# Local-attention softmax: causal and window mask folded into the max-subtraction matmuls, the high-half query spread moved from VectorE to ScalarE, and GpSimd diagonals built in two partition halves

A Trainium2 kernel in raw Bass, reviewed for correctness before it was run.

## The reference

~~~python
import numpy as np
import jax
import jax.numpy as jnp
def _softmax(x, axis=-1):
    return jax.nn.softmax(x, axis=axis)
def _gelu(x):
    return jax.nn.gelu(x, approximate=True)
def _silu(x):
    return jax.nn.silu(x)
def _sigmoid(x):
    return jax.nn.sigmoid(x)
def _layernorm(x, axis=-1, eps=1e-05):
    m = jnp.mean(x, axis=axis, keepdims=True)
    v = jnp.var(x, axis=axis, keepdims=True)
    return (x - m) / jnp.sqrt(v + eps)
def _scatter_add(tgt, idx, src, axis=0):
    return tgt.at[idx].add(src)
def _segment_sum(src, seg, n):
    return jax.ops.segment_sum(src, seg, n)
kernel_name = 'mk_seq_postln_d1_jaxref_r4_eec7fc'
def setup_inputs(seed: int=0):
    np.random.seed(seed)
    _w = jnp.asarray
    def _L0_attn_setup():
        import jax, jax.numpy as jnp
        import numpy as np
        B, T, C = (2, 512, 256)
        N_HEAD = 16
        HEAD_DIM = C // N_HEAD
        ATTN_MODE = 'local'
        LOCAL_ATTN_CTX = 64
        def build_mask(n, attn_mode, local_attn_ctx):
            i = jnp.arange(n)[:, None]
            j = jnp.arange(n)[None, :]
            causal = j <= i
            if attn_mode == 'all':
                return causal
            if attn_mode == 'local':
                return causal & (j >= i - local_attn_ctx)
            if attn_mode == 'strided':
                return causal & (j % local_attn_ctx == 0)
            raise ValueError(attn_mode)
        key = jax.random.key(seed)
        k1, k2, k3 = jax.random.split(key, 3)
        s = 0.02
        return {'x': jax.random.normal(k1, (B, T, C), dtype=jnp.float32), 'W_attn': jax.random.normal(k2, (C, 3 * C), dtype=jnp.float32) * s, 'b_attn': jnp.zeros((3 * C,), dtype=jnp.float32), 'W_proj': jax.random.normal(k3, (C, C), dtype=jnp.float32) * s, 'b_proj': jnp.zeros((C,), dtype=jnp.float32)}
    _L0_attn_in = _L0_attn_setup()
    def _L0_ffn_setup():
        import jax, jax.numpy as jnp
        import numpy as np
        LN_EPS = 1e-12
        key = jax.random.key(seed)
        ks = jax.random.split(key, 8)
        B, S, H, I, E = (4, 512, 256, 1024, 8)
        sH = 1.0 / np.sqrt(H)
        sI = 1.0 / np.sqrt(I)
        return {'hidden_states': jax.random.normal(ks[0], (B, S, H), dtype=jnp.float32), 'Wr': jax.random.uniform(ks[1], (E, H), jnp.float32, -sH, sH), 'W1': jax.random.uniform(ks[2], (E, H, I), jnp.float32, -sH, sH), 'b1': jax.random.uniform(ks[3], (E, I), jnp.float32, -sH, sH), 'Wo': jax.random.uniform(ks[4], (I, H), jnp.float32, -sI, sI), 'bo': jax.random.uniform(ks[5], (H,), jnp.float32, -sI, sI), 'gamma': jnp.ones((H,), jnp.float32), 'beta': jnp.zeros((H,), jnp.float32)}
    _L0_ffn_in = _L0_ffn_setup()
    _d = {'L0_attn_x': _L0_attn_in['x'], 'L0_attn_W_attn': _L0_attn_in['W_attn'], 'L0_attn_b_attn': _L0_attn_in['b_attn'], 'L0_attn_W_proj': _L0_attn_in['W_proj'], 'L0_attn_b_proj': _L0_attn_in['b_proj'], 'L0_ffn_Wr': _L0_ffn_in['Wr'], 'L0_ffn_W1': _L0_ffn_in['W1'], 'L0_ffn_b1': _L0_ffn_in['b1'], 'L0_ffn_Wo': _L0_ffn_in['Wo'], 'L0_ffn_bo': _L0_ffn_in['bo'], 'L0_ffn_gamma': _L0_ffn_in['gamma'], 'L0_ffn_beta': _L0_ffn_in['beta']}
    _x0 = _d['L0_attn_x']
    _d['L0_attn_x'] = jax.random.normal(jax.random.fold_in(jax.random.key(seed), 1), (2, 2048, 256), dtype=_x0.dtype)
    del _x0
    return _d
def reference(L0_attn_x, L0_attn_W_attn, L0_attn_b_attn, L0_attn_W_proj, L0_attn_b_proj, L0_ffn_Wr, L0_ffn_W1, L0_ffn_b1, L0_ffn_Wo, L0_ffn_bo, L0_ffn_gamma, L0_ffn_beta):
    def _L0_attn_ref(x, W_attn, b_attn, W_proj, b_proj):
        import jax, jax.numpy as jnp
        import numpy as np
        B, T, C = (2, 512, 256)
        N_HEAD = 16
        HEAD_DIM = C // N_HEAD
        ATTN_MODE = 'local'
        LOCAL_ATTN_CTX = 64
        def build_mask(n, attn_mode, local_attn_ctx):
            i = jnp.arange(n)[:, None]
            j = jnp.arange(n)[None, :]
            causal = j <= i
            if attn_mode == 'all':
                return causal
            if attn_mode == 'local':
                return causal & (j >= i - local_attn_ctx)
            if attn_mode == 'strided':
                return causal & (j % local_attn_ctx == 0)
            raise ValueError(attn_mode)
        b, t, c = x.shape
        qkv = x @ W_attn + b_attn
        q, k, v = jnp.split(qkv, 3, axis=-1)
        def heads(a):
            return a.reshape(b, t, N_HEAD, HEAD_DIM).transpose(0, 2, 1, 3)
        q, k, v = (heads(q), heads(k), heads(v))
        scale = 1.0 / np.sqrt(HEAD_DIM)
        scores = jnp.einsum('bhtd,bhsd->bhts', q, k) * scale
        mask = build_mask(t, ATTN_MODE, LOCAL_ATTN_CTX)
        scores = jnp.where(mask[None, None], scores, -jnp.inf)
        attn = jax.nn.softmax(scores, axis=-1)
        out = jnp.einsum('bhts,bhsd->bhtd', attn, v)
        out = out.transpose(0, 2, 1, 3).reshape(b, t, c)
        return out @ W_proj + b_proj
    def _L0_ffn_ref(hidden_states, Wr, W1, b1, Wo, bo, gamma, beta):
        import jax, jax.numpy as jnp
        import numpy as np
        LN_EPS = 1e-12
        B, S, H = hidden_states.shape
        E = Wr.shape[0]
        x = hidden_states.reshape(-1, H)
        router_logits = x @ Wr.T
        expert_idx = jnp.argmax(jax.nn.softmax(router_logits, axis=-1), axis=-1)
        inter = jnp.zeros((x.shape[0], W1.shape[2]), dtype=x.dtype)
        for e in range(E):
            mask = (expert_idx == e)[:, None].astype(x.dtype)
            inter = inter + mask * jax.nn.gelu(x @ W1[e] + b1[e], approximate=False)
        y = inter @ Wo + bo + x
        mu = jnp.mean(y, axis=-1, keepdims=True)
        var = jnp.mean(jnp.square(y - mu), axis=-1, keepdims=True)
        out = (y - mu) * jax.lax.rsqrt(var + LN_EPS) * gamma + beta
        return out.reshape(B, S, H)
    x = L0_attn_x
    x = _layernorm(x + _L0_attn_ref(x, L0_attn_W_attn, L0_attn_b_attn, L0_attn_W_proj, L0_attn_b_proj), axis=-1)
    x = _layernorm(x + _L0_ffn_ref(x, L0_ffn_Wr, L0_ffn_W1, L0_ffn_b1, L0_ffn_Wo, L0_ffn_bo, L0_ffn_gamma, L0_ffn_beta), axis=-1)
    return x
_drawn_inputs = setup_inputs
def setup_inputs(seed=0):
    import zlib
    import numpy as np
    out = dict(_drawn_inputs(seed))
    spreads = {'L0_attn_b_attn': (0.0, 0.1),
     'L0_attn_b_proj': (0.0, 0.1),
     'L0_ffn_gamma': (1.0, 0.2),
     'L0_ffn_beta': (0.0, 0.1)}
    factors = {'L0_attn_W_attn': 3.177, 'L0_ffn_b1': 8.0, 'L0_ffn_bo': 5.907}
    for name, (base, spread) in spreads.items():
        noise = np.random.default_rng([zlib.crc32(name.encode()), seed]).standard_normal(out[name].shape)
        drawn = base * np.exp(spread * noise) if base else spread * noise
        out[name] = jnp.asarray(drawn.astype(out[name].dtype))
    for name, factor in factors.items():
        out[name] = (out[name] * factor).astype(out[name].dtype)
    return out
~~~

## The kernel before

This version passed the check below.

Parts that the change does not touch are left out, as marked.

~~~python
import concourse.bass as bass
from concourse import mybir
from contextlib import ExitStack
def attention_then_routed_ffn(
    nc: bass.Bass,
    x: bass.AP,
    w_attn: bass.AP,
    b_attn: bass.AP,
    w_proj: bass.AP,
    b_proj: bass.AP,
    w_router: bass.AP,
    w1: bass.AP,
    b1: bass.AP,
    w_out: bass.AP,
    b_out: bass.AP,
    gamma: bass.AP,
    beta: bass.AP,
    out: bass.AP,
):
    f32, f16, bf16 = mybir.dt.float32, mybir.dt.float16, mybir.dt.bfloat16
    i32, u32 = mybir.dt.int32, mybir.dt.uint32
    ALU = mybir.AluOpType
    ACT = mybir.ActivationFunctionType
    AX = mybir.AxisListType
    P = 128
    B, T, C = x.shape
    E, _, I = w1.shape
    N = B * T
    HEADS = 16
    HD = C // HEADS
    BLK = 64
    SCALE = float(HD) ** -0.5
    TILES = N // P
    SEQ = T // P
    CC = C // P
    CH = HEADS // CC
    PAIRS = CH // 2
    UNITS_T = CC * 2
    IC = I // P
    SLOT_TILES = TILES + E - 1
    REGION = N + P
    SLOTS = E * REGION + (E - 1) * P
    W_UP = 64.0
    W_DOWN = 1.0 / W_UP
    EPS_OUTER, EPS_FFN = 1e-5, 1e-12
    MASKED = -1e30
    ROW = C + 1
    NO_TOKEN = 1 << 20
    UNITS = E * CC
# ... lines 50 to 53 left out
    slots = nc.dram_tensor("slots", [SLOTS, ROW], f32, kind="Internal").ap()
# ... lines 55 to 58 left out
    with ctx:
        def sb(name, shape, dt):
            return ctx.enter_context(nc.sbuf_tensor(name, shape, dt))
        def sem(name):
            return ctx.enter_context(nc.semaphore(name))
# ... lines 64 to 80 left out
        wrT = sb("wrT", [P, CC, E], f32)
        b1_in = sb("b1_in", [E * IC, P], f32)
        b1T = sb("b1T", [P, E * IC], f32)
        ident = sb("ident", [P, P], f32)
        ident_b = sb("ident_b", [P, P], bf16)
        mask_q = sb("mask_q", [P, 2, P], bf16)
        minus1 = sb("minus1", [P, P], bf16)
        band = sb("band", [P, CH], f32)
        before = sb("before", [P, P], bf16)
        ones_b = sb("ones_b", [P, P], bf16)
        fill = sb("fill", [P, ROW], f32)
        power, zero, eps_outer, eps_ffn = (sb(n, [P, 1], f32) for n in ("power", "zero", "eps_outer", "eps_ffn"))
        xin = [sb(f"xin{k}", [P, C], f32) for k in range(2)]
        xres = [sb(f"xres{k}", [P, C], f32) for k in range(2)]
        xT = [sb(f"xT_{s}", [P, CC, P], f16) for s in ("hi", "lo")]
        q = sb("q", [P, 2, CC, 2, BLK], f16)
        qbd = [sb(f"qbd{k}", [P, 2, CC, 2, CH, BLK], f16) for k in range(2)]
        k_ = [sb(f"k{k}", [P, 2, CC, BLK + P], f16) for k in range(2)]
        v_cur = [sb(f"v_cur{k}", [P, HEADS, HD + 1], f32) for k in range(2)]
        v_mid = [sb(f"v_mid{k}", [P, HEADS, HD + 1], f32) for k in range(2)]
        mx = [sb(f"mx{k}", [P, PAIRS], f32) for k in range(2)]
        diag = [sb(f"diag{k}", [P, PAIRS, P], bf16) for k in range(2)]
        probs = [sb(f"probs{u}", [P, PAIRS, P], f32) for u in range(UNITS_T)]
        rden = sb("rden", [P, CC, 2 * PAIRS], f32)
        att = sb("att", [P, 2, CC, PAIRS, HD], f32)
        attT = [sb(f"attT_{s}", [P, 2, 2, BLK], f16) for s in ("hi", "lo")]
        y = sb("y", [P, C], f32)
        stats = sb("stats", [P, 6], f32)
# ... lines 109 to 161 left out
        ps = ctx.enter_context(nc.psum_tensor("ps", [P, 8, 512], f32))
# ... lines 163 to 173 left out
        qkv_w_ld, attn_w_ld, ffn_w_ld = sem("qkv_w_ld"), sem("attn_w_ld"), sem("ffn_w_ld")
        xin_ld = [sem(f"xin_ld{k}") for k in range(2)]
        xres_ld = [sem(f"xres_ld{k}") for k in range(2)]
        w1_ld, fill_st, pad_st, pad2_st = sem("w1_ld"), sem("fill_st"), sem("pad_st"), sem("pad2_st")
        disp_st = [sem(f"disp_st{k}") for k in range(2)]
        consts_done, consts_step = sem("consts_done"), sem("consts_step")
        qbd_done = sem("qbd_done")
        whi_done, wlo_done = sem("whi_done"), sem("wlo_done")
        setupT_done, setupT_out = sem("setupT_done"), sem("setupT_out")
        xT_done, xh_done, xl_done = sem("xT_done"), sem("xh_done"), sem("xl_done")
        qk_done, qkh_done, qkl_done = sem("qk_done"), sem("qkh_done"), sem("qkl_done")
        kcar_done = sem("kcar_done")
        v_done, v_out, vlow_done, vhigh_done = sem("v_done"), sem("v_out"), sem("vlow_done"), sem("vhigh_done")
        s_done, mx_done, diag_done, st_done = sem("s_done"), sem("mx_done"), sem("diag_done"), sem("st_done")
        exp_done, pv_done = sem("exp_done"), sem("pv_done")
        rden_done, att_done, attT_done = sem("rden_done"), sem("att_done"), sem("attT_done")
        ah_done, al_done = sem("ah_done"), sem("al_done")
        proj_done, xrb_done, y_done = sem("proj_done"), sem("xrb_done"), sem("y_done")
        bn_done, mv_done, rstd_done = sem("bn_done"), sem("mv_done"), sem("rstd_done")
        x1_done, number_done, x1T_done, x1T_out = sem("x1_done"), sem("number_done"), sem("x1T_done"), sem("x1T_out")
# ... lines 194 to 211 left out
        QKV_LOADS, ATTN_LOADS, FFN_LOADS = 2, 4, 6
        N_CONSTS = 1
# ... lines 214 to 246 left out
        def _(sp):
            sp.dma_start(xin[0][:, :], x_rows[0]).then_inc(xin_ld[0], 16)
            sp.dma_start(wa_in[:, :, :], w_attn.rearrange("(k p) n -> p k n", p=P)).then_inc(qkv_w_ld, 16)
            sp.dma_start(xin[1][:, :], x_rows[1]).then_inc(xin_ld[1], 16)
            sp.dma_start(bqk_in[:, :], b_attn[0:2 * C].unsqueeze(0)).then_inc(qkv_w_ld, 16)
            sp.dma_start(bv[:, :], b_attn[2 * C:3 * C].unsqueeze(0).broadcast_to([P, C])).then_inc(attn_w_ld, 16)
            for o in range(2):
                sp.dma_start(wp_in[:, o, :], w_proj.rearrange("(n o d) c -> o n d c", o=2, d=HD)[o])\
                    .then_inc(attn_w_ld, 16)
            sp.dma_start(bp[:, :], b_proj.unsqueeze(0).broadcast_to([P, C])).then_inc(attn_w_ld, 16)
            sp.wait_ge(consts_done, N_CONSTS)
            sp.dma_start(slots[E * REGION:SLOTS, :].rearrange("(j p) c -> p j c", p=P),
                         fill[:, :].unsqueeze(1).broadcast_to([P, E - 1, ROW])).then_inc(fill_st, 16)
            def body(t, p, hf):
                if not isinstance(t, int) or t + 2 < TILES:
                    wait(sp, xT_done, t + 1)
# ... lines 263 to 265 left out
                if p == 0:
                    wait(sp, w1l_done, 2 * hf)
                    sp.dma_start(w1_in[:, :], w1_units[hf]).then_inc(w1_ld, 16)
            for t in range(3):
                body(t, t % 2, t // 2)
# ... lines 271 to 276 left out
            for e in range(E // 2):
                at = sp.value_load(pad_at[0:1, e:e + 1], min_val=0, max_val=SLOTS - P)
                sp.dma_start(slots[bass.ds(at, P), :], fill[:, :]).then_inc(pad_st, 16)
            sp.wait_ge(bases_known, 1)
            def rows_of(j, first, last):
                at = sp.value_load(base[0:1, bass.ds(j, 1)], min_val=0, max_val=SLOTS - P)
                return slots[bass.ds(at, P), first:last]
# ... lines 284 to 286 left out
            for k in range(2):
                sp.wait_ge(disp_st[k], 16 * TILES // 2)
            sp.dma_start(xa[0][:, :], rows_of(0, 0, C)).then_inc(xa_ld[0], 16)
            sp.dma_start(xa[1][:, :], rows_of(1, 0, C)).then_inc(xa_ld[1], 16)
            sp.dma_start(xr[0][:, :], rows_of(0, 0, C)).then_inc(xr_ld[0], 16)
            sp.wait_ge(sT_done, 1)
            sp.dma_start(xa[0][:, :], rows_of(2, 0, C)).then_inc(xa_ld[0], 16)
            def loads(j, p, hf):
                if not isinstance(j, int) or j + 3 < SLOT_TILES:
                    src = rows_of(j + 3, 0, C)
# ... lines 297 to 315 left out
        def _(pool):
            step = [0]
            def link(ins):
                step[0] += 1
                ins.then_inc(consts_step, 1)
                pool.wait_ge(consts_step, step[0])
            link(nc.gpsimd.memset(ident[:, :], 0.0))
# ... lines 323 to 333 left out
            nc.gpsimd.memset(ones16[:, :], 1.0)
            link(nc.gpsimd.memset(mask_q[:, :, :], 0.0))
            for e in range(2):
                r = slice(BLK * e, BLK * e + BLK)
                for sign, base in ((1, 0), (-1, BLK)):
                    link(nc.gpsimd.affine_select(
                        out=mask_q[r, :, :], in_=mask_q[r, :, :], compare_op=ALU.is_ge, fill=MASKED,
                        base=base, pattern=[[0, 2], [sign, P]], channel_multiplier=-sign))
            link(nc.gpsimd.memset(mask_q[:, 0, 0:BLK], MASKED))
            nc.gpsimd.memset(minus1[:, :], -1.0)
            for k in range(2):
                nc.gpsimd.memset(v_cur[k][:, :, :], 1.0)
                nc.gpsimd.memset(v_mid[k][:, :, :], 1.0)
            nc.gpsimd.memset(k_[0][:, :, :, 0:BLK], 0.0)
            link(nc.gpsimd.memset(ones_b[:, :], 1.0))
            link(nc.gpsimd.affine_select(out=before[:, :], in_=ones_b[:, :], compare_op=ALU.is_ge, fill=0.0,
                                         base=-1, pattern=[[1, P]], channel_multiplier=-1))
            for k in range(2):
# ... lines 352 to 366 left out
            def body(t, p, hf, nxt, cur, prv, old):
                if cur:
                    pool.wait_ge(qkl_done, t + 1)
                    wait(pool, st_done, 4 * t)
                    nc.gpsimd.tensor_tensor(k_[1 - p][:, :, :, 0:BLK], k_[p][:, :, :, P:P + BLK],
                                            zero[:, :].unsqueeze(2).unsqueeze(3).broadcast_to([P, 2, CC, BLK]),
                                            ALU.add)\
                        .then_inc(kcar_done, 1)
                def diagonals(u):
                    pool.wait_ge(mx_done, 4 * t + u + 1)
                    wait(pool, st_done, 4 * t + u - 1)
                    nc.gpsimd.tensor_tensor(
                        diag[u % 2][:, :, :], ident_b[:, :].unsqueeze(1).broadcast_to([P, PAIRS, P]),
                        mx[u % 2][:, :].unsqueeze(2).broadcast_to([P, PAIRS, P]), ALU.mult).then_inc(diag_done, 1)
                if cur:
                    diagonals(0)
                if prv:
                    pool.wait_ge(xres_ld[1 - p], 16 * (hf + p))
                    nc.gpsimd.tensor_tensor(xres[1 - p][:, :], xres[1 - p][:, :], bp[:, :], ALU.add)\
                        .then_inc(xrb_done, 1)
                if cur:
                    diagonals(1)
                    diagonals(2)
                if prv:
                    pool.wait_ge(mv_done, t)
                    wait(pool, x1_done, t - 1)
                    nc.gpsimd.tensor_tensor(veps[:, :], meanvar[:, 1:2], eps_outer[:, :], ALU.add)\
                        .then_inc(veps_done, 1)
                    pool.wait_ge(veps_done, t)
                    nc.gpsimd.tensor_tensor(rstd[:, :], veps[:, :], power[:, :], ALU.pow).then_inc(rstd_done, 1)
                if cur:
                    diagonals(3)
                if prv and not (isinstance(t, int) and t < 3):
                    wait(pool, disp_st[1 - p], 16 * (hf + p - 1))
                    wait(pool, number_done, t - 3)
                    nc.gpsimd.tensor_tensor(row[1 - p][:, C:ROW], row[1 - p][:, C:ROW], two_tiles[:, :], ALU.add)\
                        .then_inc(number_done, 1)
                if old:
# ... lines 405 to 409 left out
                    nc.gpsimd.indirect_dma_start(
                        out=slots, out_offset=bass.IndirectOffsetOnAxis(ap=slot_of[p][:, :], axis=0),
                        in_=row[p][:, :], in_offset=None, bounds_check=SLOTS - 1, oob_is_err=False)\
                        .then_inc(disp_st[p], 16)
            walk_tokens(pool, body)
            pool.wait_ge(ffn_w_ld, 16 * FFN_LOADS)
            def body3(j, p, hf, load, up, down, norm):
                if norm:
                    pool.wait_ge(mva_done, j)
# ... lines 419 to 424 left out
                if down:
                    pool.wait_ge(xr_ld[p], 16 * (hf + 1))
                    wait(pool, y2_done, j - 1)
                    nc.gpsimd.tensor_tensor(xbo[p], xr[p][:, :], bo[:, :], ALU.add).then_inc(xbo_done, 1)
                    wait(pool, z_done, j - 1)
                    nc.gpsimd.tensor_tensor(xbe[p], xr[p][:, :], bet[:, :], ALU.add).then_inc(xbe_done, 1)
                if norm:
                    pool.wait_ge(mvb_done, j)
# ... lines 433 to 449 left out
        def _(act):
            for dst, src in ((wr_in[:, :], w_router), (b1_in[:, :], b1.rearrange("e (k p) -> (e k) p", p=P)),
                             (wo_in[:, :, :], w_out.rearrange("(k p) n -> p k n", p=P)),
                             (bo[:, :], b_out.unsqueeze(0).broadcast_to([P, C])),
                             (gam[:, :], gamma.unsqueeze(0).broadcast_to([P, C])),
                             (bet[:, :], beta.unsqueeze(0).broadcast_to([P, C]))):
                act.dma_start(dst, src).then_inc(ffn_w_ld, 16)
            act.wait_ge(qkv_w_ld, 16 * QKV_LOADS)
            nc.scalar.activation(wa[0][:, :, :], wa_in[:, :, :], ACT.Copy, scale=W_UP).then_inc(whi_done, 1)
            act.wait_ge(consts_done, N_CONSTS)
            nc.scalar.activation(bqk[0:1, :], bqk_in[:, :], ACT.Copy, scale=W_UP).then_inc(whi_done, 1)
            def later_weights():
                act.wait_ge(setupT_done, 1)
                nc.scalar.activation(wrT[:, :, :], ps[:, 1, 0:CC * E].rearrange("p (k e) -> p k e", k=CC), ACT.Copy)
                nc.scalar.activation(b1T[:, :], ps[:, 1, P:P + E * IC], ACT.Copy).then_inc(setupT_out, 1)
                act.wait_ge(attn_w_ld, 16 * ATTN_LOADS)
                nc.scalar.activation(wp[0][:, :, :], wp_in[:, :, :], ACT.Copy, scale=W_UP).then_inc(whi_done, 1)
                act.wait_ge(ffn_w_ld, 16 * FFN_LOADS)
                nc.scalar.activation(wo[0][:, :, :], wo_in[:, :, :], ACT.Copy, scale=W_UP).then_inc(whi_done, 1)
            def body(t, p, hf, nxt, cur, prv, old):
                if old:
                    act.wait_ge(lg_done, t - 1)
                    wait(act, onehot_done, t - 2)
                    nc.scalar.activation(logits[:, :], ps_m[:, 0:E], ACT.Copy).then_inc(lg_out, 1)
                if nxt:
                    act.wait_ge(xT_done, t + 2)
                    wait(act, v_done, t + 1)
                    nc.scalar.activation(xT[0][:, :, :], ps_x, ACT.Copy).then_inc(xh_done, 1)
                if prv:
                    act.wait_ge(attT_done, t)
                    wait(act, proj_done, t - 1)
                    nc.scalar.activation(attT[0][:, :, :, :], ps_aT, ACT.Copy).then_inc(ah_done, 1)
                    piece, cols = hf + p - 1, slice((1 - p) * I // 2, (2 - p) * I // 2)
                    act.wait_ge(w1_ld, 16 * (hf + p))
                    nc.scalar.activation(w1s[0][:, piece, cols], w1_in[:, cols], ACT.Copy, scale=W_UP)\
                        .then_inc(w1h_done, 1)
                if nxt:
                    act.wait_ge(qk_done, t + 2)
                    wait(act, st_done, 4 * t)
                    wait(act, kcar_done, t)
                    wait(act, qbd_done, t + 1)
                    nc.scalar.activation(k_[1 - p][:, 0, :, BLK:BLK + P], ps_qk[:, CC:2 * CC, :], ACT.Copy,
                                         scale=W_DOWN)
                    nc.scalar.activation(q[:, 0, :, :, :].rearrange("p c b q -> p c (b q)"), ps_qk[:, 0:CC, :],
                                         ACT.Copy, scale=W_DOWN).then_inc(qkh_done, 1)
                if isinstance(t, int) and t < 0:
                    later_weights()
                def exps(u):
                    act.wait_ge(st_done, 4 * t + u + 1)
                    wait(act, pv_done, 4 * t + u - 3)
                    nc.scalar.activation(probs[u][:, :, :], ps_t[u % 2].rearrange("p (a q) -> p a q", a=PAIRS),
                                         ACT.Exp, scale=SCALE).then_inc(exp_done, 1)
                if cur:
                    exps(0)
                    act.wait_ge(v_out, t + 1)
                    wait(act, pv_done, 4 * t)
                    nc.scalar.activation(v_mid[1 - p][0:BLK, :, 0:HD], v_cur[p][BLK:P, :, 0:HD], ACT.Copy)\
                        .then_inc(vlow_done, 1)
                    exps(1)
                    exps(2)
                    exps(3)
                if nxt:
                    act.wait_ge(v_out, t + 2)
                    nc.scalar.activation(v_mid[1 - p][BLK:P, :, 0:HD], v_cur[1 - p][0:BLK, :, 0:HD], ACT.Copy)\
                        .then_inc(vhigh_done, 1)
                if prv:
                    act.wait_ge(x1T_done, t)
                    wait(act, lg_done, t - 1)
                    nc.scalar.activation(x1T[:, :, :], ps_x, ACT.Copy).then_inc(x1T_out, 1)
            walk_tokens(act, body)
            def body3(j, p, hf, load, up, down, norm):
                if load:
                    act.wait_ge(sT_done, j + 3)
                    wait(act, h_done, 2 * j + 2)
                    nc.scalar.activation(sT[p][0][:, :, :], ps_sx[p], ACT.Copy).then_inc(sh_done, 1)
                if up:
                    e = act.value_load(expert[0:1, bass.ds(j + 1, 1)], min_val=0, max_val=E - 1)
                    wait(act, hl_done, 2 * j)
                    for half in range(2):
# ... lines 529 to 538 left out
                        nc.scalar.activation(h[1 - p][0][:, ics[0]:ics[-1] + 1, :],
                                             g[1 - p][:, ics[0]:ics[-1] + 1, :], ACT.Copy).then_inc(hh_done, 1)
            act.wait_ge(pads_known, 1)
            for e in range(E // 2, E):
                at = act.value_load(pad_at[0:1, e:e + 1], min_val=0, max_val=SLOTS - P)
                act.dma_start(slots[bass.ds(at, P), :], fill[:, :]).then_inc(pad2_st, 16)
            nc.scalar.activation(table_in[:, :], zero[0:1, :], ACT.Gelu)
            act.wait_ge(slots_known, 1)
            walk_slots(act, body3)
        @block.vector
        def _(dve):
            dve.wait_ge(whi_done, 1)
            nc.vector.scalar_tensor_tensor(wa[1][:, :, :], wa_in[:, :, :], W_UP, wa[0][:, :, :],
                                           ALU.mult, ALU.subtract).then_inc(wlo_done, 1)
            dve.wait_ge(whi_done, 2)
            nc.vector.scalar_tensor_tensor(bqk[32:33, :], bqk_in[:, :], W_UP, bqk[0:1, :],
                                           ALU.mult, ALU.subtract).then_inc(wlo_done, 1)
            def later_weights():
                dve.wait_ge(whi_done, 3)
                nc.vector.scalar_tensor_tensor(wp[1][:, :, :], wp_in[:, :, :], W_UP, wp[0][:, :, :],
                                               ALU.mult, ALU.subtract).then_inc(wlo_done, 1)
                dve.wait_ge(whi_done, 4)
                nc.vector.scalar_tensor_tensor(wo[1][:, :, :], wo_in[:, :, :], W_UP, wo[0][:, :, :],
                                               ALU.mult, ALU.subtract).then_inc(wlo_done, 1)
            def body(t, p, hf, nxt, cur, prv, old):
                def maxima(u):
                    dve.wait_ge(s_done, 4 * t + u + 1)
                    wait(dve, diag_done, 4 * t + u - 1)
                    nc.vector.tensor_reduce(mx[u % 2][:, :], ps_s[u % 2].rearrange("p (a k) -> p a k", k=P),
                                            AX.X, ALU.max).then_inc(mx_done, 1)
                def spread(s):
                    for n in range(CH):
                        last = nc.vector.tensor_scalar(
                            qbd[1 - p][:, s, :, :, n, :].rearrange("p c b q -> p (c b) q"),
                            q[:, s, :, :, :].rearrange("p c b q -> p (c b) q"), band[:, n:n + 1], None, ALU.mult)
                    return last
                if prv:
                    dve.wait_ge(pv_done, 4 * t)
                    wait(dve, att_done, t - 1)
                    for e in range(2):
                        r, one = slice(BLK * e, BLK * e + BLK), e * (HD + 1) + HD
                        last = nc.vector.reciprocal(rden[r, :, :], ps_o[r, :, :, one])
                    last.then_inc(rden_done, 1)
# ... lines 582 to 597 left out
                if old:
                    dve.wait_ge(top_done, t - 1)
                    nc.vector.scalar_tensor_tensor(pick[:, :], logits[:, :], top[:, :], desc[:, :],
                                                   ALU.is_equal, ALU.mult).then_inc(pick_done, 1)
                if nxt:
                    dve.wait_ge(xh_done, t + 2)
# ... lines 604 to 606 left out
                if old:
                    dve.wait_ge(pick_done, t - 1)
                    nc.vector.tensor_reduce(first[:, :], pick[:, :], AX.X, ALU.max).then_inc(first_done, 1)
                if cur:
                    maxima(1)
# ... lines 612 to 616 left out
                if prv:
                    dve.wait_ge(ah_done, t)
                    wait(dve, proj_done, t - 1)
                    nc.vector.tensor_tensor(attT[1][:, :, :, :], ps_aT, attT[0][:, :, :, :], ALU.subtract)\
                        .then_inc(al_done, 1)
                    piece, cols = hf + p - 1, slice((1 - p) * I // 2, (2 - p) * I // 2)
                    dve.wait_ge(w1h_done, t)
                    nc.vector.scalar_tensor_tensor(w1s[1][:, piece, cols], w1_in[:, cols], W_UP,
                                                   w1s[0][:, piece, cols], ALU.mult, ALU.subtract)\
                        .then_inc(w1l_done, 1)
                if nxt:
                    dve.wait_ge(qkh_done, t + 2)
                    wait(dve, st_done, 4 * t)
                    wait(dve, kcar_done, t)
                    wait(dve, qbd_done, t + 1)
                    nc.vector.scalar_tensor_tensor(k_[1 - p][:, 1, :, BLK:BLK + P], ps_qk[:, CC:2 * CC, :], W_DOWN,
                                                   k_[1 - p][:, 0, :, BLK:BLK + P], ALU.mult, ALU.subtract)
                    nc.vector.scalar_tensor_tensor(
                        q[:, 1, :, :, :].rearrange("p c b q -> p c (b q)"), ps_qk[:, 0:CC, :], W_DOWN,
                        q[:, 0, :, :, :].rearrange("p c b q -> p c (b q)"), ALU.mult, ALU.subtract)\
                        .then_inc(qkl_done, 1)
                if prv:
# ... lines 639 to 641 left out
                    nc.vector.scalar_tensor_tensor(y[:, :], ps_m[:, 0:C], W_DOWN, xres[1 - p][:, :],
                                                   ALU.mult, ALU.add).then_inc(y_done, 1)
                if old:
                    dve.wait_ge(rank_done, t - 1)
# ... lines 646 to 652 left out
                if old:
                    dve.wait_ge(place_done, t - 1)
                    dve.wait_ge(onehot_done, t - 1)
                    nc.vector.tensor_tensor(placed[:, :], place[:, :], onehot[:, :], ALU.mult).then_inc(placed_done, 1)
                if prv:
                    dve.wait_ge(y_done, t)
# ... lines 659 to 663 left out
                if old:
                    dve.wait_ge(placed_done, t - 1)
                    nc.vector.tensor_reduce(slot_f[:, :], placed[:, :], AX.X, ALU.add).then_inc(slotf_done, 1)
                if cur:
                    maxima(3)
                if old:
                    apart(dve)
                    dve.wait_ge(slotf_done, t - 1)
                    wait(dve, disp_st[p], 16 * (hf - 1))
                    nc.vector.tensor_copy(slot_of[p][:, :], slot_f[:, :]).then_inc(slot_done, 1)
                if nxt:
                    spread(0)
                if prv:
                    dve.wait_ge(rstd_done, t)
                    wait(dve, x1T_done, t - 2)
                    wait(dve, disp_st[1 - p], 16 * (hf + p - 1))
                    nc.vector.tensor_scalar(row[1 - p][:, 0:C], y[:, :], meanvar[:, 0:1], rstd[:, :],
                                            ALU.subtract, ALU.mult).then_inc(x1_done, 1)
                if nxt:
                    dve.wait_ge(qkl_done, t + 2)
                    spread(1).then_inc(qbd_done, 1)
                    dve.wait_ge(v_done, t + 2)
                    if isinstance(t, int) and t < 0:
                        dve.wait_ge(attn_w_ld, 16 * ATTN_LOADS)
                    wait(dve, pv_done, 4 * t)
                    wait(dve, vlow_done, t)
                    wait(dve, vhigh_done, t)
                    nc.vector.scalar_tensor_tensor(
                        v_cur[1 - p][:, :, 0:HD], ps_m[:, 0:C].rearrange("p (h d) -> p h d", h=HEADS), W_DOWN,
                        bv[:, :].rearrange("p (h d) -> p h d", h=HEADS), ALU.mult, ALU.add).then_inc(v_out, 1)
                if isinstance(t, int) and t < 0:
                    later_weights()
            walk_tokens(dve, body)
            step = [0]
            def link(ins):
                step[0] += 1
                ins.then_inc(table_step, 1)
                dve.wait_ge(table_step, step[0])
            dve.wait_ge(next_done, TILES)
# ... lines 703 to 718 left out
            nc.vector.tensor_copy(expert[:, :], expert_f[:, :]).then_inc(slots_known, 1)
            def body3(j, p, hf, load, up, down, norm):
                def split(j, buf, half):
                    a, b = half * IC // 2, (half + 1) * IC // 2
# ... lines 723 to 726 left out
                if norm:
# ... lines 728 to 730 left out
                    nc.vector.scalar_tensor_tensor(y2, ps_y[1 - p], W_DOWN, xbo[1 - p],
                                                   ALU.mult, ALU.add).then_inc(y2_done, 1)
                    dve.wait_ge(y2_done, j)
                    nc.vector.bn_stats(stats_a[:, :], y2).then_inc(bna_done, 1)
# ... lines 735 to 745 left out
                if norm:
                    dve.wait_ge(mva_done, j)
                    wait(dve, z_done, j - 1)
                    nc.vector.scalar_tensor_tensor(ng, y2, mv_a[:, 0:1], gam[:, :],
                                                   ALU.subtract, ALU.mult).then_inc(ng_done, 1)
                    dve.wait_ge(rsa_done, j)
                    dve.wait_ge(ng_done, j)
                    dve.wait_ge(xbe_done, j)
                    wait(dve, fin_done, j - 1)
                    nc.vector.scalar_tensor_tensor(z, ng, rs_a[:, :], xbe[1 - p],
                                                   ALU.mult, ALU.add).then_inc(z_done, 1)
                    dve.wait_ge(z_done, j)
                    nc.vector.bn_stats(stats_b[:, :], z).then_inc(bnb_done, 1)
# ... lines 759 to 764 left out
                if norm:
                    apart(dve)
                    dve.wait_ge(token_ld[1 - p], 16 * (hf + p))
                    wait(dve, out_st[1 - p], 16 * (hf + p - 1))
                    nc.vector.tensor_copy(token_i[1 - p][:, :], token[1 - p][:, 1:2]).then_inc(number_out, 1)
                if norm:
                    dve.wait_ge(rsb_done, j)
                    wait(dve, out_st[1 - p], 16 * (hf + p - 1))
                    nc.vector.tensor_scalar(fin[1 - p], z, mv_b[:, 0:1], rs_b[:, :],
                                            ALU.subtract, ALU.mult).then_inc(fin_done, 1)
            walk_slots(dve, body3)
        @block.tensor
        def _(pe):
            mm = nc.tensor.matmul
            def product(dst, left, right, start=True, stop=True):
                terms = [(l, r) for k in range(len(left)) for l, r in
                         ((left[k][0], right[k][0]), (left[k][1], right[k][0]), (left[k][0], right[k][1]))]
# ... lines 782 to 791 left out
            def body(t, p, hf, nxt, cur, prv, old):
                var = variant(t) if cur else 0
                def mask(b):
                    return mask_q[:, bass.ds(var, 1), :].rearrange("p a k -> p (a k)") if b == 0 else mask_q[:, 1, :]
                def scores(u):
                    c, b = u // 2, u % 2
                    if u == 0:
                        pe.wait_ge(qbd_done, t + 1)
                        wait(pe, kcar_done, t)
                    wait(pe, mx_done, 4 * t + u - 1)
                    mm(ps_s[u % 2].rearrange("p (a k) -> p a k", a=PAIRS), ident_b[:, :],
                       mask(b).unsqueeze(1).broadcast_to([P, PAIRS, P]),
                       start=True, stop=False, skip_group_check=True)
                    for a in range(PAIRS):
                        last = mm(ps_s[u % 2][:, a * P:(a + 1) * P],
                                  qbd[p][:, 0, c, b, 2 * a:2 * a + 2, :].rearrange("p e q -> p (e q)"),
                                  k_[p][:, 0, c, BLK * b:BLK * b + P],
                                  start=False, stop=a == PAIRS - 1, skip_group_check=True)
                    last.then_inc(s_done, 1)
                def scores_t(u):
                    c, b = u // 2, u % 2
                    wait(pe, exp_done, 4 * t + u - 1)
                    mm(ps_t[u % 2].rearrange("p (a q) -> p a q", a=PAIRS), mask(b),
                       ident_b[:, :].unsqueeze(1).broadcast_to([P, PAIRS, P]),
                       start=True, stop=False, skip_group_check=True)
                    for klo, qlo in ((0, 0), (1, 0), (0, 1)):
                        mm(ps_t[u % 2], k_[p][:, klo, c, BLK * b:BLK * b + P],
                           qbd[p][:, qlo, c, b, :, :].rearrange("p h q -> p (h q)"),
                           start=False, stop=False, skip_group_check=True)
                def less_maxima(u):
                    pe.wait_ge(diag_done, 4 * t + u + 1)
                    mm(ps_t[u % 2], minus1[:, :], diag[u % 2][:, :, :].rearrange("p a q -> p (a q)"),
                       start=False, stop=True, skip_group_check=True).then_inc(st_done, 1)
                def values(u):
                    c, b = u // 2, u % 2
                    pe.wait_ge(exp_done, 4 * t + u + 1)
                    if u == 0:
                        pe.wait_ge(vhigh_done, t + 1)
                        wait(pe, vlow_done, t)
                        wait(pe, att_done, t)
                    for a in range(PAIRS):
                        h0 = CH * c + 2 * a
                        last = mm(ps_o[:, c, b * PAIRS + a, :], probs[u][:, a, :],
# ... lines 835 to 846 left out
                if nxt:
                    pe.wait_ge(xin_ld[1 - p], 16 * (hf + p + 1))
                    wait(pe, x1T_out, t - 1)
                    for k in range(CC):
# ... lines 851 to 877 left out
                if old:
# ... lines 879 to 883 left out
                    mm(ps_rank[:, 0:E], before[:, :], onehot[:, :], start=True, stop=True)
                    mm(ps_rank[:, E:2 * E], ones_b[:, :], onehot[:, :], start=True, stop=True).then_inc(rank_done, 1)
                if prv:
                    pe.wait_ge(al_done, t)
# ... lines 888 to 913 left out
                if prv:
                    pe.wait_ge(x1_done, t)
                    wait(pe, qkl_done, t + 2 if nxt else 0)
                    for k in range(CC):
                        last = nc.tensor.transpose(ps_x[:, k, :], row[1 - p][:, k * P:(k + 1) * P], ident[:, :])
# ... lines 919 to 922 left out
            TURNS = 17
            def body3(j, p, hf, load, up, down, norm):
                if load:
                    pe.wait_ge(xa_ld[p], 16 * (hf + 2))
                    wait(pe, sl_done, j + 1)
                    for k in range(CC):
# ... lines 929 to 935 left out
                if down:
                    wait(pe, y2_done, j - 1)
                def output(first, last):
                    for n in range(first, last):
                        ic, (hs, ws) = n // 3, ((0, 0), (1, 0), (0, 1))[n % 3]
# ... lines 941 to 943 left out
                        if n == 3 * IC - 1:
                            ins.then_inc(ffn_done, 1)
                for ic in range(IC):
                    half, col = ic // (IC // 2), (ic % (IC // 2)) * P
# ... lines 948 to 964 left out
_INS = ['L0_attn_x', 'L0_attn_W_attn', 'L0_attn_b_attn', 'L0_attn_W_proj', 'L0_attn_b_proj', 'L0_ffn_Wr',
        'L0_ffn_W1', 'L0_ffn_b1', 'L0_ffn_Wo', 'L0_ffn_bo', 'L0_ffn_gamma', 'L0_ffn_beta']
_OUTS = [((2, 2048, 256), 'float32')]
def kernel(**inputs):
# ... lines 969 to 974 left out
    for name in _INS:
        a = _np.ascontiguousarray(inputs[name])
        arrays[f"in_{name}_dram"] = a
        args.append(nc.dram_tensor(f"in_{name}_dram", a.shape, _mybir.dt.from_np(a.dtype), kind="ExternalInput").ap())
    for i, (shape, dtype) in enumerate(_OUTS):
        dt = _mybir.dt.from_np(_np.dtype(dtype))
        args.append(nc.dram_tensor(f"out_{i}_dram", shape, dt, kind="ExternalOutput").ap())
# ... lines 982 to 986 left out
~~~

## The change

The transposed scores no longer spend a full-width matmul on the mask. Each head-parity half of the max subtraction uses 64 contraction rows for the negated maxima and the other 64 rows, with a constant identity, for the mask, so one pass over the 512 columns adds both. The block-diagonal spread of the high half of q moves to ScalarE, between the exponentials, which relieves VectorE. GpSimd now writes only the 64x64 diagonals that carry maxima and finishes all four units before the layer-norm scale.

~~~diff
--- before.py
+++ after.py
@@ -83,9 +83,10 @@
         b1T = sb("b1T", [P, E * IC], f32)
         ident = sb("ident", [P, P], f32)
         ident_b = sb("ident_b", [P, P], bf16)
         mask_q = sb("mask_q", [P, 2, P], bf16)
-        minus1 = sb("minus1", [P, P], bf16)
+        mask_k = sb("mask_k", [P, 2, 2, P], bf16)
+        eye64 = sb("eye64", [P, BLK], bf16)
         band = sb("band", [P, CH], f32)
         before = sb("before", [P, P], bf16)
         ones_b = sb("ones_b", [P, P], bf16)
         fill = sb("fill", [P, ROW], f32)
@@ -98,9 +99,9 @@
         k_ = [sb(f"k{k}", [P, 2, CC, BLK + P], f16) for k in range(2)]
         v_cur = [sb(f"v_cur{k}", [P, HEADS, HD + 1], f32) for k in range(2)]
         v_mid = [sb(f"v_mid{k}", [P, HEADS, HD + 1], f32) for k in range(2)]
         mx = [sb(f"mx{k}", [P, PAIRS], f32) for k in range(2)]
-        diag = [sb(f"diag{k}", [P, PAIRS, P], bf16) for k in range(2)]
+        diag = [sb(f"diag{k}", [P, 2, PAIRS, BLK], bf16) for k in range(2)]
         probs = [sb(f"probs{u}", [P, PAIRS, P], f32) for u in range(UNITS_T)]
         rden = sb("rden", [P, CC, 2 * PAIRS], f32)
         att = sb("att", [P, 2, CC, PAIRS, HD], f32)
         attT = [sb(f"attT_{s}", [P, 2, 2, BLK], f16) for s in ("hi", "lo")]
@@ -176,16 +177,16 @@
         xres_ld = [sem(f"xres_ld{k}") for k in range(2)]
         w1_ld, fill_st, pad_st, pad2_st = sem("w1_ld"), sem("fill_st"), sem("pad_st"), sem("pad2_st")
         disp_st = [sem(f"disp_st{k}") for k in range(2)]
         consts_done, consts_step = sem("consts_done"), sem("consts_step")
-        qbd_done = sem("qbd_done")
+        qbdh_done, qbd_done, masks_done = sem("qbdh_done"), sem("qbd_done"), sem("masks_done")
         whi_done, wlo_done = sem("whi_done"), sem("wlo_done")
         setupT_done, setupT_out = sem("setupT_done"), sem("setupT_out")
         xT_done, xh_done, xl_done = sem("xT_done"), sem("xh_done"), sem("xl_done")
         qk_done, qkh_done, qkl_done = sem("qk_done"), sem("qkh_done"), sem("qkl_done")
         kcar_done = sem("kcar_done")
         v_done, v_out, vlow_done, vhigh_done = sem("v_done"), sem("v_out"), sem("vlow_done"), sem("vhigh_done")
-        s_done, mx_done, diag_done, st_done = sem("s_done"), sem("mx_done"), sem("diag_done"), sem("st_done")
+        s_done, mx_done, diaglow_done, diag_done, st_done = sem("s_done"), sem("mx_done"), sem("diaglow_done"), sem("diag_done"), sem("st_done")
         exp_done, pv_done = sem("exp_done"), sem("pv_done")
         rden_done, att_done, attT_done = sem("rden_done"), sem("att_done"), sem("attT_done")
         ah_done, al_done = sem("ah_done"), sem("al_done")
         proj_done, xrb_done, y_done = sem("proj_done"), sem("xrb_done"), sem("y_done")
@@ -338,10 +339,11 @@
                 for sign, base in ((1, 0), (-1, BLK)):
                     link(nc.gpsimd.affine_select(
                         out=mask_q[r, :, :], in_=mask_q[r, :, :], compare_op=ALU.is_ge, fill=MASKED,
                         base=base, pattern=[[0, 2], [sign, P]], channel_multiplier=-sign))
-            link(nc.gpsimd.memset(mask_q[:, 0, 0:BLK], MASKED))
-            nc.gpsimd.memset(minus1[:, :], -1.0)
+            nc.gpsimd.memset(mask_q[:, 0, 0:BLK], MASKED)
+            nc.gpsimd.tensor_tensor(eye64[:, :], ident[:, 0:BLK], ident[:, BLK:P], ALU.add)
+            nc.gpsimd.memset(mask_k[:, :, :, :], -1.0).then_inc(masks_done, 1)
             for k in range(2):
                 nc.gpsimd.memset(v_cur[k][:, :, :], 1.0)
                 nc.gpsimd.memset(v_mid[k][:, :, :], 1.0)
             nc.gpsimd.memset(k_[0][:, :, :, 0:BLK], 0.0)
@@ -374,29 +376,40 @@
                         .then_inc(kcar_done, 1)
                 def diagonals(u):
                     pool.wait_ge(mx_done, 4 * t + u + 1)
                     wait(pool, st_done, 4 * t + u - 1)
-                    nc.gpsimd.tensor_tensor(
-                        diag[u % 2][:, :, :], ident_b[:, :].unsqueeze(1).broadcast_to([P, PAIRS, P]),
-                        mx[u % 2][:, :].unsqueeze(2).broadcast_to([P, PAIRS, P]), ALU.mult).then_inc(diag_done, 1)
+                    wait(pool, diag_done, 4 * t + u)
+                    for e in range(2):
+                        r = slice(BLK * e, BLK * e + BLK)
+                        if e == 1:
+                            pool.wait_ge(diaglow_done, 4 * t + u + 1)
+                            if u == 0:
+                                wait(pool, disp_st[1 - p], 16 * (hf + p - 1))
+                        nc.gpsimd.tensor_tensor(
+                            diag[u % 2][r, e, :, :], eye64[r, :].unsqueeze(1).broadcast_to([BLK, PAIRS, BLK]),
+                            mx[u % 2][r, :].unsqueeze(2).broadcast_to([BLK, PAIRS, BLK]), ALU.mult)\
+                            .then_inc(diag_done if e else diaglow_done, 1)
                 if cur:
                     diagonals(0)
+                if cur:
+                    pool.wait_ge(diag_done, 4 * t + 1)
                 if prv:
                     pool.wait_ge(xres_ld[1 - p], 16 * (hf + p))
                     nc.gpsimd.tensor_tensor(xres[1 - p][:, :], xres[1 - p][:, :], bp[:, :], ALU.add)\
                         .then_inc(xrb_done, 1)
                 if cur:
                     diagonals(1)
                     diagonals(2)
+                if cur:
+                    diagonals(3)
+                    pool.wait_ge(diag_done, 4 * t + 4)
                 if prv:
                     pool.wait_ge(mv_done, t)
                     wait(pool, x1_done, t - 1)
                     nc.gpsimd.tensor_tensor(veps[:, :], meanvar[:, 1:2], eps_outer[:, :], ALU.add)\
                         .then_inc(veps_done, 1)
                     pool.wait_ge(veps_done, t)
                     nc.gpsimd.tensor_tensor(rstd[:, :], veps[:, :], power[:, :], ALU.pow).then_inc(rstd_done, 1)
-                if cur:
-                    diagonals(3)
                 if prv and not (isinstance(t, int) and t < 3):
                     wait(pool, disp_st[1 - p], 16 * (hf + p - 1))
                     wait(pool, number_done, t - 3)
                     nc.gpsimd.tensor_tensor(row[1 - p][:, C:ROW], row[1 - p][:, C:ROW], two_tiles[:, :], ALU.add)\
@@ -453,8 +466,15 @@
                              (bo[:, :], b_out.unsqueeze(0).broadcast_to([P, C])),
                              (gam[:, :], gamma.unsqueeze(0).broadcast_to([P, C])),
                              (bet[:, :], beta.unsqueeze(0).broadcast_to([P, C]))):
                 act.dma_start(dst, src).then_inc(ffn_w_ld, 16)
+            act.wait_ge(masks_done, 1)
+            for e in range(2):
+                r = slice(BLK * (1 - e), BLK * (1 - e) + BLK)
+                nc.scalar.activation(mask_k[r, e, :, :], mask_q[r, :, :], ACT.Copy)
+                for k in range(2):
+                    nc.scalar.activation(diag[k][r, e, :, :],
+                                         eye64[r, :].unsqueeze(1).broadcast_to([BLK, PAIRS, BLK]), ACT.Copy)
             act.wait_ge(qkv_w_ld, 16 * QKV_LOADS)
             nc.scalar.activation(wa[0][:, :, :], wa_in[:, :, :], ACT.Copy, scale=W_UP).then_inc(whi_done, 1)
             act.wait_ge(consts_done, N_CONSTS)
             nc.scalar.activation(bqk[0:1, :], bqk_in[:, :], ACT.Copy, scale=W_UP).then_inc(whi_done, 1)
@@ -486,15 +506,21 @@
                 if nxt:
                     act.wait_ge(qk_done, t + 2)
                     wait(act, st_done, 4 * t)
                     wait(act, kcar_done, t)
-                    wait(act, qbd_done, t + 1)
                     nc.scalar.activation(k_[1 - p][:, 0, :, BLK:BLK + P], ps_qk[:, CC:2 * CC, :], ACT.Copy,
                                          scale=W_DOWN)
                     nc.scalar.activation(q[:, 0, :, :, :].rearrange("p c b q -> p c (b q)"), ps_qk[:, 0:CC, :],
                                          ACT.Copy, scale=W_DOWN).then_inc(qkh_done, 1)
                 if isinstance(t, int) and t < 0:
                     later_weights()
+                def spread(first, last):
+                    for n in range(first, last):
+                        ins = nc.scalar.activation(
+                            qbd[1 - p][:, 0, :, :, n, :].rearrange("p c b q -> p (c b) q"),
+                            q[:, 0, :, :, :].rearrange("p c b q -> p (c b) q"), ACT.Copy, scale=band[:, n:n + 1])
+                    if last == CH:
+                        ins.then_inc(qbdh_done, 1)
                 def exps(u):
                     act.wait_ge(st_done, 4 * t + u + 1)
                     wait(act, pv_done, 4 * t + u - 3)
                     nc.scalar.activation(probs[u][:, :, :], ps_t[u % 2].rearrange("p (a q) -> p a q", a=PAIRS),
@@ -504,10 +530,20 @@
                     act.wait_ge(v_out, t + 1)
                     wait(act, pv_done, 4 * t)
                     nc.scalar.activation(v_mid[1 - p][0:BLK, :, 0:HD], v_cur[p][BLK:P, :, 0:HD], ACT.Copy)\
                         .then_inc(vlow_done, 1)
+                if nxt:
+                    act.wait_ge(qkh_done, t + 2)
+                    spread(0, 3)
+                if cur:
                     exps(1)
+                if nxt:
+                    spread(3, 6)
+                if cur:
                     exps(2)
+                if nxt:
+                    spread(6, CH)
+                if cur:
                     exps(3)
                 if nxt:
                     act.wait_ge(v_out, t + 2)
                     nc.scalar.activation(v_mid[1 - p][BLK:P, :, 0:HD], v_cur[1 - p][0:BLK, :, 0:HD], ACT.Copy)\
@@ -565,14 +601,8 @@
                     dve.wait_ge(s_done, 4 * t + u + 1)
                     wait(dve, diag_done, 4 * t + u - 1)
                     nc.vector.tensor_reduce(mx[u % 2][:, :], ps_s[u % 2].rearrange("p (a k) -> p a k", k=P),
                                             AX.X, ALU.max).then_inc(mx_done, 1)
-                def spread(s):
-                    for n in range(CH):
-                        last = nc.vector.tensor_scalar(
-                            qbd[1 - p][:, s, :, :, n, :].rearrange("p c b q -> p (c b) q"),
-                            q[:, s, :, :, :].rearrange("p c b q -> p (c b) q"), band[:, n:n + 1], None, ALU.mult)
-                    return last
                 if prv:
                     dve.wait_ge(pv_done, 4 * t)
                     wait(dve, att_done, t - 1)
                     for e in range(2):
@@ -627,9 +657,8 @@
                 if nxt:
                     dve.wait_ge(qkh_done, t + 2)
                     wait(dve, st_done, 4 * t)
                     wait(dve, kcar_done, t)
-                    wait(dve, qbd_done, t + 1)
                     nc.vector.scalar_tensor_tensor(k_[1 - p][:, 1, :, BLK:BLK + P], ps_qk[:, CC:2 * CC, :], W_DOWN,
                                                    k_[1 - p][:, 0, :, BLK:BLK + P], ALU.mult, ALU.subtract)
                     nc.vector.scalar_tensor_tensor(
                         q[:, 1, :, :, :].rearrange("p c b q -> p c (b q)"), ps_qk[:, 0:CC, :], W_DOWN,
@@ -670,19 +699,21 @@
                     apart(dve)
                     dve.wait_ge(slotf_done, t - 1)
                     wait(dve, disp_st[p], 16 * (hf - 1))
                     nc.vector.tensor_copy(slot_of[p][:, :], slot_f[:, :]).then_inc(slot_done, 1)
-                if nxt:
-                    spread(0)
                 if prv:
                     dve.wait_ge(rstd_done, t)
                     wait(dve, x1T_done, t - 2)
                     wait(dve, disp_st[1 - p], 16 * (hf + p - 1))
                     nc.vector.tensor_scalar(row[1 - p][:, 0:C], y[:, :], meanvar[:, 0:1], rstd[:, :],
                                             ALU.subtract, ALU.mult).then_inc(x1_done, 1)
                 if nxt:
                     dve.wait_ge(qkl_done, t + 2)
-                    spread(1).then_inc(qbd_done, 1)
+                    for n in range(CH):
+                        last = nc.vector.tensor_scalar(
+                            qbd[1 - p][:, 1, :, :, n, :].rearrange("p c b q -> p (c b) q"),
+                            q[:, 1, :, :, :].rearrange("p c b q -> p (c b) q"), band[:, n:n + 1], None, ALU.mult)
+                    last.then_inc(qbd_done, 1)
                     dve.wait_ge(v_done, t + 2)
                     if isinstance(t, int) and t < 0:
                         dve.wait_ge(attn_w_ld, 16 * ATTN_LOADS)
                     wait(dve, pv_done, 4 * t)
@@ -795,8 +826,9 @@
                     return mask_q[:, bass.ds(var, 1), :].rearrange("p a k -> p (a k)") if b == 0 else mask_q[:, 1, :]
                 def scores(u):
                     c, b = u // 2, u % 2
                     if u == 0:
+                        pe.wait_ge(qbdh_done, t + 1)
                         pe.wait_ge(qbd_done, t + 1)
                         wait(pe, kcar_done, t)
                     wait(pe, mx_done, 4 * t + u - 1)
                     mm(ps_s[u % 2].rearrange("p (a k) -> p a k", a=PAIRS), ident_b[:, :],
@@ -810,19 +842,21 @@
                     last.then_inc(s_done, 1)
                 def scores_t(u):
                     c, b = u // 2, u % 2
                     wait(pe, exp_done, 4 * t + u - 1)
-                    mm(ps_t[u % 2].rearrange("p (a q) -> p a q", a=PAIRS), mask(b),
-                       ident_b[:, :].unsqueeze(1).broadcast_to([P, PAIRS, P]),
-                       start=True, stop=False, skip_group_check=True)
                     for klo, qlo in ((0, 0), (1, 0), (0, 1)):
                         mm(ps_t[u % 2], k_[p][:, klo, c, BLK * b:BLK * b + P],
                            qbd[p][:, qlo, c, b, :, :].rearrange("p h q -> p (h q)"),
-                           start=False, stop=False, skip_group_check=True)
+                           start=klo + qlo == 0, stop=False, skip_group_check=True)
                 def less_maxima(u):
+                    b = u % 2
                     pe.wait_ge(diag_done, 4 * t + u + 1)
-                    mm(ps_t[u % 2], minus1[:, :], diag[u % 2][:, :, :].rearrange("p a q -> p (a q)"),
-                       start=False, stop=True, skip_group_check=True).then_inc(st_done, 1)
+                    for e in range(2):
+                        left = mask_k[:, e, bass.ds(var, 1), :].rearrange("p a k -> p (a k)") if b == 0 \
+                            else mask_k[:, e, 1, :]
+                        last = mm(ps_t[u % 2].rearrange("p (a e q) -> p a e q", a=PAIRS, e=2)[:, :, e, :], left,
+                                  diag[u % 2][:, e, :, :], start=False, stop=True, skip_group_check=True)
+                    last.then_inc(st_done, 1)
                 def values(u):
                     c, b = u // 2, u % 2
                     pe.wait_ge(exp_done, 4 * t + u + 1)
                     if u == 0:
~~~

## The check

The check is the build for the chip, then a run in the instruction-level simulator with its race detector on. The run must end, and the outputs must be finite and agree with the reference within bounds. The ways it can end:

A. it passes
B. a data race: two accesses to the same memory (SBUF, PSUM or DRAM) that nothing orders, a PSUM bank conflict among them
C. a semaphore race: a wait that different increments can meet, or an increment or clear that is not ordered with a wait and can change what the wait sees
D. deadlock or hang: instructions wait on each other for ever, whether the build finds the cycle, the simulator stops, or the run times out
E. NaN or inf turns up in an output or on the way
F. wrong values: finite, but they differ from the reference by more than the check allows
G. a read of memory that was never written or still holds another tile's data, or an access out of bounds
H. the build refuses the kernel: no space, an operand or instruction that the hardware rules do not allow, or a check of the builder such as low-precision accumulation
I. the chip stops the program with an error

## The review, before the run

**Algebra of the folded mask.** `less_maxima` contracts `mask_k[:, e, var, :]` with `diag[u % 2][:, e, :, :]`.
- Rows of half `e` give -1 · `mx[64e+q, a]`.
- Rows of half 1-e give `mask_q[64(1-e)+q, var, k]` times the identity from `eye64`.
- Both halves of `mask_q` are built with the same base and pattern, so taking the opposite half is correct.
- The output view `"p (a e q) -> p a e q"` matches head order 2a+e in `qbd`.
- -1e30 times zero is zero, and masked entries reach `Exp` as a large finite negative.

**PSUM flags.** `start=klo + qlo == 0` holds only for the first of three matmuls, and that one covers all 512 columns. Both `less_maxima` matmuls then accumulate onto set bits. `st_done` rides on the second.

**Initialisation.** `mask_k` is memset to -1. `masks_done` is on that 128-partition memset, which follows the `mask_q` and `eye64` writes in Pool order. ScalarE then fills the opposite halves of `mask_k` and of both `diag` buffers. It does so before every `whi_done` and `qbdh_done`, which PE waits on directly or through VectorE. Pool never overwrites the constant halves.

**Diagonals.** For each unit, Pool increments `diaglow_done`, waits for 4t+u+1, then increments `diag_done`.
- PE's wait for `diag_done` 4t+u+1 therefore covers both halves.
- VectorE's reuse of `mx` at 4t+u-1 still means unit u-2 is fully read.
- Reuse of `diag` is held by `st_done` 4t+u-1.
- Each semaphore has one writer, and successive increments are separated by waits.

**The added `disp_st[1 - p]` wait.** 16·(hf+p-1) equals the dispatches of that parity through tile t-3, which Pool issued in trip t-1. At t=3 it needs 16, from tile 0 in trip 2. There is no cycle.

**Pool reorder.** `diagonals(3)` now precedes `rstd`. VectorE runs `maxima(3)` before `dve.wait_ge(rstd_done, t)`. PE's wait on `x1_done` is in its last visible block. Nothing shown makes `mx_done` 4t+4 depend on `rstd_done`.

**Removed `qbd_done` waits.** This place deserves the least trust.
- VectorE writes `q[:, 1]` after `maxima(1)`, whose scores follow `scores(0)` with its `qbd_done` t+1 wait. Its own earlier reads are therefore done.
- ScalarE writes `q[:, 0]`, which VectorE still reads for the low half until `qkl_done`. `act.wait_ge(qk_done, t + 2)` covers this if PE may not refill the single `ps_qk` before VectorE has read it. PE needs that order anyway, either by its own `qkl_done` wait or by `scores(0)` coming first.
- ScalarE's own spread reads of `q[:, 0]` precede the write in program order. For t≥1, `attT_done` t also depends on `exps(3)` of the previous trip, which follows the spread. At t=0 only program order and the hidden PE order remain, and this is a same-engine write after a read.

**qbd buffers.** ScalarE writes `qbd[1-p][:, 0]` and VectorE writes `[:, 1]`, which are disjoint. Both engines waited `st_done` 4t, so tile t-1 no longer needs the buffer. `qbdh_done` counts one per `nxt` trip starting at t=-1, and PE waits t+1. `spread` waits `qkh_done` before reading `q`. `band` is ready after `consts_done`.

**Rules and space.** Half-partition operands start at 0 or 64, and both Pool inputs share a start. The Trainium skill's ScalarE page allows a per-partition scale in an ACTIVATE; multiplying by 0 or 1 is exact in f16. SBUF grows by 896 bytes per partition: `mask_k` 1024 plus `eye64` 128 minus `minus1` 256. Three more semaphores look harmless. The full allocation list is not visible.

Chances: A 0.76, B 0.09, C 0.03, D 0.04, E 0.01, F 0.02, G 0.01, H 0.03, I 0.01.

Forecast: A

## The result

The version passed the check.

## Why

No run leaves part of the change out, so the pass shows that the whole holds. The reasons below come from the printed code and from the pass of the version before.

**The first write of `ps_t`.** The separate mask matmul used to open the group. Now `start=klo + qlo == 0` is true only for the pair (0, 0), and that matmul covers all 512 columns. The later matmuls add to it. With `start=False` left on all three, nothing would clear the accumulate bits, and the group would add to whatever the bank held wherever a bit was still set; the Trainium skill's PSUM page calls such a group undefined.

**One pass for mask and maximum.** For parity `e`, rows of half `e` carry -1 and `eye64` times `mx`. Rows of the other half carry the mask and a constant identity. Pool writes only `diag[u % 2][r, e, :, :]` with `r` in half `e`, so the constant halves survive every unit. A write over all 128 partitions would have scaled the mask by `mx`. The other half of `mask_q` serves because both halves get the same `base` and `pattern`. The sub-view `"p (a e q) -> p a e q"` picks head 2a+e, as `qbd` is laid out.

**Setup order.** `masks_done` is on the last of three Pool writes, and ScalarE waits for it before copying into `mask_k` and `diag`. ScalarE increments `qbdh_done` later in its order, and PE waits for `qbdh_done` before its first scores.

**Two writes, one count.** The lower half raises `diaglow_done`. Pool waits for 4t+u+1 before it issues the upper half, which raises `diag_done`. PE's `pe.wait_ge(diag_done, 4 * t + u + 1)` then means both halves. If both had raised `diag_done`, with PE's wait unchanged, the count would rise by two per unit and PE could start early.

**Buffer `qbd[1 - p]`.** Its last readers belong to tile t-1, whose fourth unit brings `st_done` to 4t. ScalarE and VectorE both wait for 4t earlier in the trip, and they write disjoint slices. `qbdh_done` rises once per `nxt` trip, so tile t needs t+1.

**The removed `qbd_done` waits.** ScalarE overwrites `q[:, 0]` while VectorE may still need the old values to form `q[:, 1]`. That VectorE instruction reads `ps_qk[:, 0:CC, :]` as well. PE may refill `ps_qk` only after that read, and ScalarE waits `qk_done` t+2 for the refill. The old ScalarE wait stood after that same `qk_done` wait in the trip, so it was not what protected the refill. The earlier version passed with the race detector on, and no PE line around the refill is in the diff. The visible `wait(pe, qkl_done, t + 2 if nxt else 0)` gives the same order from trip 2 on, if `prv` starts at trip 1.

**Pool order.** `diagonals(3)` now comes before `rstd`. In VectorE's code `maxima(3)` precedes `dve.wait_ge(rstd_done, t)`, so on VectorE the maximum that Pool waits for does not need `rstd`. PE's call order for the scores is left out; the pass shows that it closes no cycle.

**Not settled.** Part of PE's body is left out, so the refill order in trips 0 and 1 rests on the two passes. The purpose of the extra `disp_st` wait inside `diagonals(0)` is not shown. Its value matches dispatches issued by the trip before.

## On a chip

A simulator pass leaves the timing on silicon open: the new spread ends in a same-engine write after read on `q[:, 0]`, and at trip 0 the printed waits `pe.wait_ge(qbdh_done, t + 1)` and `act.wait_ge(qk_done, t + 2)` hold it if PE's left-out lines call `scores(0)` before the refill; from trip 1 on ScalarE's `act.wait_ge(attT_done, t)` comes first. The Trainium skill's GPSIMD page says consecutive Pool instructions are no barrier between its cores; by the code, the three setup writes touch no partition of another core, and `masks_done` is raised by a write over all partitions. Nothing shown ran on a chip (not run).

## The review in hindsight

The forecast was right. The deciding steps were the `start` flag over all 512 columns, the constant halves that Pool never touches, and the separate `diaglow_done` count. Each can be read off the diff.

One step was left conditional. On the removed waits the review wrote that the `qk_done` wait "covers this if PE may not refill the single `ps_qk` before VectorE has read it", said that PE needs that order anyway, and gave two possible reasons. That is the right argument: the VectorE instruction that reads `q[:, 0]` also reads `ps_qk`, and ScalarE waits for the refill, so the order that protects the bank protects `q` too. It could have added that the version before passed the race detector with no PE line around the refill changed. The visible line `wait(pe, qkl_done, t + 2 if nxt else 0)` covers refills from trip 2 on, if `prv` starts at trip 1. The review did not use the pass of the version before, though its conclusion stands.

## What to carry to other kernels

When a wait is removed, list the remaining readers of the buffer and look for another operand of the same instruction that is still guarded; its order carries over if the writer itself waits for something that the guard places after that instruction's completion. When one write becomes two, count the increments per unit again and make sure that the value the reader waits for means both halves. When the opening matmul of an accumulation group is dropped, check that the start flag has moved to the matmul that is now issued first, and that this one writes in the bank and touches every 32-partition quadrant the group uses.
